# A change to a kernel

A Trainium2 kernel in raw Bass. Each change is traced through the code before it is run; then its result is given, and at the end why.

## The inputs

From the reference program:

~~~python
kernel_name = 'mk_prb_d1_jaxref_r8_3a9162'
~~~

The reference program's inputs, by name, type and shape:

~~~text
L0_attn_x: float32 [8, 512, 128]
L0_attn_norm_w: float32 [128]
L0_attn_in_proj_w: float32 [512, 128]
L0_attn_conv_w: float32 [256, 1, 4]
L0_attn_conv_b: float32 [256]
L0_attn_x_proj_w: float32 [40, 256]
L0_attn_dt_proj_w: float32 [256, 8]
L0_attn_dt_proj_b: float32 [256]
L0_attn_A_log: float32 [256, 16]
L0_attn_D_param: float32 [256]
L0_attn_out_proj_w: float32 [128, 256]
L0_ffn_w_router: float32 [8, 128]
L0_ffn_w_gate: float32 [8, 128, 352]
L0_ffn_w_up: float32 [8, 128, 352]
L0_ffn_w_down: float32 [8, 352, 128]
~~~

## The kernel

This version passes the check below. Parts that the changes do not touch are left out, as marked.

~~~python
import numpy as np
import concourse.bass as bass
from concourse import mybir
from contextlib import ExitStack
FP32 = mybir.dt.float32
FP16 = mybir.dt.float16
# ... lines 7 to 13 stand in the diff
    HW = H + 2
    TT = T // P
    NT = NB * TT
# ... lines 17 to 23 stand in the diff
    FS = F // NF
    FW = F - (NF - 1) * FS
    FN = [FS] * (NF - 1) + [FW]
    NJ = 72
# ... lines 28 to 30 left out
    NW = 4
# ... lines 32 to 34 left out
    RMS_EPS = float(np.finfo(np.float32).eps)
    ST_ROOT, ST_NORM = 6, 13
# ... lines 37 to 40 left out
    with ctx:
        def sb(name, shape, dt=FP32):
            return ctx.enter_context(nc.sbuf_tensor(name, shape, dt))
        def sem(name):
            return ctx.enter_context(nc.semaphore(name))
        id_sb = sb("id_sb", [P, P])
        rank_sb = sb("rank_sb", [P, E])
        nw_sb = sb("nw_sb", [P, 1])
        wk_sb = sb("wk_sb", [P, K, C])
        wz_sb = sb("wz_sb", [P, C])
        cb_sb = sb("cb_sb", [P, NH])
        xp_sb = sb("xp_sb", [P, NH, R + 2 * S])
        dtw_full = sb("dtw_sb", [2 * S + R, C])
        dtw_sb = dtw_full[2 * S:2 * S + R, :]
        dd_sb = sb("dd_sb", [P, NH, P])
        dtb_sb = sb("dtb_sb", [P, NH])
# ... lines 57 to 77 left out
        which = sb("which", [P, NJ])
# ... lines 79 to 106 left out
        u_sb = [sb(f"u_sb{i}", [P, NH, T]) for i in range(3)]
        zs_sb = sb("zs_sb", [P, NH, T])
        delta = [sb(f"delta{i}", [P, NH, T]) for i in range(2)]
        du = [sb(f"du{i}", [P, NH, T]) for i in range(2)]
        bct_full = sb("bct_full", [P, T])
        bct = bct_full[0:2 * S + R, :]
        du_t = sb("du_t", [P, 2, T])
        sign_sb = sb("sign_sb", [P, 3])
        cbh_sb = sb("cbh_sb", [P, NH])
        bc_sb = [sb(f"bc_sb{i}", [P, TT, 2 * S]) for i in range(2)]
        sp_m = sb("sp_m", [P, NH, T])
        sp_y = sb("sp_y", [P, NH, T])
        sp_e = sb("sp_e", [P, NH, T])
        sp_d = sb("sp_d", [P, NH, T])
        dbu = [sb(f"dbu{i}", [P, NH, T]) for i in range(2)]
        dbuT = [v[:, :, :].rearrange("p h t -> p (h t)").rearrange("p (t c) -> p t c", c=C) for v in dbu]
        duT = du_t[:, :, :].rearrange("p h t -> p (h t)").rearrange("p (t c) -> p t c", c=C)
        da = [sb(f"da{i}", [P, NH, T]) for i in range(ND)]
        h_sb = [sb(f"h_sb{i}", [P, NH, T]) for i in range(2)]
        g_sb = sb("g_sb", [P, NH, T])
        by_time = lambda v: v[:, :, :].rearrange("p h t -> p (h t)").rearrange("p (t c) -> p t c", c=C)
        y_sb, y_end = by_time(g_sb), by_time(delta[0])
        b_ring = [xn_all[:, :, :].rearrange("p n h -> p (n h)")[:, i * CH * T:(i + 1) * CH * T].rearrange("p (s t) -> p s t", t=T)
# ... lines 130 to 137 stand in the diff
        count = wgu_sb[2][:, NT * E:NT * E + E]
        tkey = wgu_sb[0][0:1, 0:NJ * E].rearrange("p (j e) -> p j e", e=E)
        red4 = wgu_sb[1][:, 512:512 + NT * 4].rearrange("p (n e) -> p n e", e=4)
        red2 = wgu_sb[1][:, 640:640 + NT * 2].rearrange("p (n e) -> p n e", e=2)
# ... lines 142 to 148 left out
        yg = [pair(xh_flat[:, i * 2 * T:(i + 1) * 2 * T]) for i in range(3)]
# ... lines 150 to 152 left out
        assert NH * C == T and K == TT
        bank = [ctx.enter_context(nc.psum_tensor(f"bank{i}", [P, 512], FP32)) for i in range(8)]
        DBU = bank[0:2]
        XD = bank[5]
        HT = [bank[2 + q][:, :].rearrange("p (a c) -> p a c", a=2) for q in range(2)]
        YB = bank[2:4]
        FB = bank[4:6]
        GB, UB = bank[6], bank[7]
# ... lines 161 to 167 stand in the diff
                   exp_rt x_pad acc_w g_mm u_mm bct_rdy dbu_p row_mm dbu_0 b_st b_in0 b_in1 c_in0 c_in1
                   br_mm dbu_rdy da_rdy h_rdy p_rdy acc_mm y_out dd_rdy xc_mm x_th x_half u_rdy v_mm
                   v_out bc_mm bc_rdy z_mm z_rdy z_one o_ev sp_exp sp_ln sp_rem sp_w sp_sum z_th delta_rdy du_rdy
                   dut_mm dut_rdy yb_mm g_rdy o_mm o_rdy o_out""".split()
# ... lines 172 to 230 left out
        own = [delta[1][:, 0:2, :], du[1][:, 0:2, :], g_sb[:, 0:2, :], u_sb[2][:, 0:2, :]]
        def turned(b):
            return b in (0, NB - 2, NB - 1)
# ... lines 234 to 240 stand in the diff
            for i, (n0, n1) in enumerate(XP):
                if i == 1:
                    sp.wait_ge(s["in_first"], FIRST)
                sp.dma_start(x_sb[:, n0:n1, :], x_v[:, n0:n1, :]).then_inc(s[f"in_x{i}"], 16)
            for dst, src_of in ((dtw_sb, dt_proj), (wr_sb[:, :], w_router), (xp_sb[:, :, :], x_proj),
                                (a_sb[:, :, :], a_log), (rank_sb[:, :], rank8), (before_sb[:, :], before), (tri_sb[:, :, :], tri),
                                (lanes_sb[:, :], lanes), (lanes16_sb[:, :], lanes16), (d_sb[:, :], d_par), (wo_sb[:, :, :], w_out)):
                sp.dma_start(dst, src_of).then_inc(s["in_rest"], 16)
            def rows_kept(i):
                sp.wait_ge(s["xn_w"], (i + 1) * NT // 2)
                sp.wait_ge(s["wt_set"], 2)
                n = NT // 2
                sp.dma_start(xn_rows[bass.ds(i * n * P, n * P), :].rearrange("(n p) h -> p n h", p=P),
                             xn_all[:, i * n:(i + 1) * n, :]).then_inc(s[f"xn_o{i}"], 16)
            def store(j):
                wait(sp, "ys_rdy", j + 1)
                sp.dma_start(y_slots[bass.ds(j * P, P), :], ys[j % 2][:, :]).then_inc(s[f"ys_out{j % 2}"], 16)
            def weights(j):
                wait(sp, "dn_mm", j - NW + 1)
                i = j % NW
                e = sp.value_load(texp[0:1, bass.ds(j, 1)], min_val=0, max_val=E - 1)
                sp.dma_start(wgu_sb[i][:, :], w_gu[bass.ds(e, 1), :, :].rearrange("a p f -> p (a f)")).then_inc(s[f"w_in{i}"], 16)
                sp.dma_start(wd_sb[i][:, :, :].rearrange("p c h -> p (c h)"),
                             w_dn[bass.ds(e, 1), :, :].rearrange("a p f -> p (a f)")).then_inc(s[f"w_in{i}"], 16)
            sp.wait_ge(s["ones"], 1)
            def rows_out(b):
                sp.wait_ge(s["bct_rdy"], b + 1)
                sp.dma_start(b_rows[bass.ds(b * 2 * S, 2 * S), :], bct_full[0:2 * S, :]).then_inc(s["b_st"], 16)
            def rows_in(b, c):
                if c == 0:
                    sp.wait_ge(s["b_st"], 16 * (b + 1))
                m = (b - 1) * (S // CH) + c
                wait(sp, "dbu_p", pooled_before(S + CH * (m - 1)))
                sp.dma_start(b_ring[c % 2], b_rows[bass.ds(b * 2 * S + c * CH, CH), :].rearrange("(a s) t -> a (s t)", a=1).to_broadcast([P, CH * T])).then_inc(s[f"b_in{c % 2}"], 16)
            def spread_rows(dst, row, n):
                src_of = b_rows[bass.ds(row, n), :].rearrange("(a s) t -> a (s t)", a=1).to_broadcast([P, n * T])
                return sp.dma_start(dst, src_of)
            def out_rows_in(b, c):
                wait(sp, "p_rdy", 2 * S * b + 2 * CH * (c - 1) if b else 0)
                spread_rows(c_ring[c % 2], b * 2 * S + S + c * CH, CH).then_inc(s[f"c_in{c % 2}"], 16)
# ... lines 281 to 287 stand in the diff
                    out_rows_in(b, 1 + k // 4)
                if b < NB - 1:
                    if k == 4:
# ... lines 291 to 309 left out
            sp.wait_ge(s["xh_pe"], 4)
            out_rows_in(0, 2)
            rows_out(1)
            sp.wait_ge(s["xh_pe"], NB)
# ... lines 314 to 316 left out
            sp.wait_ge(s["acc_w"], NB)
            sp.wait_ge(s["xn_o0"], 16)
            rows_in(1, 0)
            sp.wait_ge(s["xn_o1"], 16)
            rows_in(1, 1)
            out_rows_in(1, 0)
            sp.wait_ge(s["texp_rdy"], 1)
# ... lines 324 to 328 left out
            for b in (5, 0, 1, 2, 6, 3, 4):
                if b in (5, 6):
                    sp.wait_ge(s["o_rdy"], b + 1)
                elif b in SUMMED:
                    sp.wait_ge(s["comb"], b + 1)
                else:
                    sp.wait_ge(s[f"both{b}"], 16 * TT)
                sp.dma_start(out_v[:, b * TT:(b + 1) * TT, :], acc[:, b * TT:(b + 1) * TT, :]).then_inc(s["o_out"], 16)
            for i in range(2):
                wait(sp, "o_rdy", NB + i)
                n = (NB - 1) * TT + 2 * i
                sp.dma_start(out_v[:, n:n + 2, :], acc[:, n:n + 2, :]).then_inc(s["o_out"], 16)
            sp.wait_ge(s["o_out"], 16 * (NB + 1))
        def raise_sum(eng, ops, b, hf):
            eng.wait_ge(s["sp_exp"], 2 * b + hf + 1)
            ops.tensor_tensor(sp_m[:, hf, :], sp_m[:, hf, :], sp_y[:, hf, :], ALU.add).then_inc(s["sp_sum"], 1)
        def correct(eng, ops, b, hf):
            eng.wait_ge(s["sp_corr"], b)
            eng.wait_ge(s["sp_sum"], 2 * b + hf + 1)
            ops.tensor_tensor(sp_m[:, hf, :], sp_m[:, hf, :], sp_e[:, hf, :], ALU.subtract).then_inc(s["sp_rem"], 1)
        def remainder(eng, ops, b, halves=(0, 1)):
            for hf in halves:
                raise_sum(eng, ops, b, hf)
            for hf in halves:
                correct(eng, ops, b, hf)
        def softplus(eng, ops, b, q, halves=(0, 1)):
            eng.wait_ge(s["sp_ln"], b + 2)
# ... lines 356 to 358 left out
            for hf in halves:
                eng.wait_ge(s["sp_rem"], 2 * b + hf + 1)
                ops.tensor_tensor(delta[q][:, hf, :], sp_d[:, hf, :], sp_m[:, hf, :], ALU.add).then_inc(s["delta_rdy"], 1)
        def input_scale(eng, ops, b, q, halves=(0, 1)):
            if b == 2:
                eng.wait_ge(s["dut_mm"], 2)
            for hf in halves:
                eng.wait_ge(s["delta_rdy"], 2 * b + hf + 1)
# ... lines 367 to 374 stand in the diff
                act.wait_ge(s["st"], n)
                nc.scalar.activation(both[1][:, :, sl], both[0][:, :, sl], ACT.Sqrt).then_inc(s["rms_rt"], 1)
            def xh_out(b):
                act.wait_ge(s["xh_pe"], b + 1)
                nc.scalar.activation(xhT[:, b, K - 1:], XHB[:, :], ACT.Copy).then_inc(s["xhT_c"], 1)
            def totals_out():
                act.wait_ge(s["tot_mm"], 1)
                nc.scalar.activation(totc[:, :], LGB[:, 0:2], ACT.Copy).then_inc(s["tot_out"], 1)
            def ranks_out():
                act.wait_ge(s["rk_mm"], 1)
                nc.scalar.activation(wgu_sb[2][:, 0:NT * E + E], LGB[:, 0:NT * E + E], ACT.Copy).then_inc(s["rk_out"], 1)
# ... lines 386 to 392 stand in the diff
                i = IN_SBUF.index(n)
                for hf in range(NH):
                    if i >= ND:
# ... lines 396 to 398 left out
                    nc.scalar.activation(da_of(n)[:, hf, :], delta[b % 2][:, hf, :], ACT.Exp,
                                         scale=a_sb[:, hf, k:k + 1]).then_inc(s["da_rdy"], 1)
            def decay_bank(n, hf):
# ... lines 402 to 408 left out
                nc.scalar.activation(bank_of(b, m)[:, :], delta[b % 2][:, hf, :], ACT.Exp,
                                     scale=a_sb[:, hf, k:k + 1]).then_inc(s["da_rdy"], 1)
            def scaled(n):
# ... lines 412 to 421 left out
                for t in range(TT):
                    last = nc.scalar.activation(dbuT[k % 2][:, t, :], duT[:, t, :], ACT.Copy,
                                                scale=bc_sb[q][:, t, k:k + 1])
                last.then_inc(s["dbuT_a"], 1)
            def input_turned(i):
                if i == 1:
                    act.wait_ge(s["o_rdy"], 5)
                for c in range(2):
                    act.wait_ge(s["dut_mm"], 2 * i + c + 1)
                    at = bank[2 + c] if i == 0 else FB[1 - c]
                    nc.scalar.activation(duT[:, 2 * c:2 * c + 2, :], at[:, :].rearrange("p (a c) -> p a c", a=2),
                                         ACT.Copy).then_inc(s["dut_rdy"], 1)
# ... lines 434 to 536 left out
            def z_gate(b, k):
# ... lines 538 to 548 left out
                nc.scalar.activation(zs_sb[:, hf, :], z_bank(b)[:, :], ACT.Tanh, scale=0.5).then_inc(s["z_th"], 1)
                if 0 < b < 6:
                    act.wait_ge(s["z_th"], 2 * b + i + 1)
                    nc.scalar.activation(zs_sb[:, hf, :], zs_sb[:, hf, :], ACT.Identity, bias=sign_sb[:, 0:1]).then_inc(s["z_one"], 1)
            def projected(b):
                act.wait_ge(s["o_mm"], b + 1)
                act.wait_ge(s["z_rdy"], 2 * b + 3)
                nc.scalar.activation(du_t[:, 1, :], FB[0][:, :], ACT.Copy).then_inc(s["o_ev"], 1)
            def y_evac(b):
                last = (b + 1) * S if b < NB - 1 else (NB - 1) * S + TURNED + 1
                for i in range(2):
                    wait(act, "acc_mm", 2 * last - 1 + i)
                    at = y_sb if b < NB - 1 else y_end
                    nc.scalar.activation(at[:, 2 * i:2 * i + 2, :], HT[i], ACT.Copy).then_inc(s["y_out"], 1)
            def slots_out(j):
                act.wait_ge(s["xt_mm"], j + 1)
                wait(act, "u_mm", j - 1)
                nc.scalar.activation(xT[j % 2][:, :], XD[:, 0:P], ACT.Copy).then_inc(s["xt_rdy"], 1)
# ... lines 567 to 569 left out
                nc.scalar.activation(wts[:, j:j + 1], at[:, H + 1:H + 2], ACT.Identity, bias=at[:, H:H + 1],
                                     scale=second[:, j:j + 1]).then_inc(s["wt_rdy"], 1)
            def gate_out(j):
                act.wait_ge(s["g_mm"], j + 1)
                wait(act, "ga_rdy", j)
                nc.scalar.activation(th[:, :], GB[0:FW, 0:NF * P], ACT.Tanh, scale=0.5).then_inc(s["th_rdy"], 1)
            def out_out(j):
# ... lines 577 to 579 left out
                nc.scalar.activation(ys[j % 2][:, :], XD[:, P:P + H], ACT.Copy, scale=wts[:, j:j + 1]).then_inc(s["ys_rdy"], 1)
            def silu(c, hf):
                act.wait_ge(s["xc_mm"], 2 * c + hf + 1)
                if hf == 0:
                    act.wait_ge(s["in_late"], 32)
                nc.scalar.activation(u_sb[c % 3][:, hf, :], FB[hf][:, :], ACT.Silu,
                                     bias=cb_sb[:, hf:hf + 1]).then_inc(s["u_rdy"], 1)
            def half_tanh(c, hf):
# ... lines 588 to 592 left out
                nc.scalar.activation(at, FB[0][:, :], ACT.Tanh, scale=0.5,
                                     bias=cbh_sb[:, hf:hf + 1]).then_inc(s["x_th"], 1)
                act.wait_ge(s["x_th"], 2 * (c - 1) + hf + 1)
                nc.scalar.activation(at, at, ACT.Identity, scale=0.5, bias=sign_sb[:, 2:3]).then_inc(s["x_half"], 1)
            def rows(c):
                act.wait_ge(s["br_mm"], c + 1)
                wait(act, "b_st", 16 * c)
                nc.scalar.activation(bct, FB[0][0:2 * S + R, :], ACT.Copy).then_inc(s["bct_rdy"], 1)
            def magnitudes(c, hf):
# ... lines 602 to 604 left out
                at = FB[0 if c else hf]
                if c:
                    nc.scalar.activation(sp_m[:, hf, :], at[:, :], ACT.Relu, bias=dtb_sb[:, hf:hf + 1])
                nc.scalar.activation(sp_y[:, hf, :], at[:, :], ACT.Abs, bias=dtb_sb[:, hf:hf + 1]).then_inc(s["v_out"], 1)
            def vanishing(c, hf):
                act.wait_ge(s["v_out"], 2 * c + hf + 1)
                nc.scalar.activation(sp_y[:, hf, :], sp_y[:, hf, :], ACT.Exp, scale=-1.0).then_inc(s["sp_exp"], 1)
            def rounded(c):
                act.wait_ge(s["sp_exp"], 2 * c + 2)
                nc.scalar.activation(sp_d[:, :, :], sp_y[:, :, :], ACT.Identity, bias=sign_sb[:, 0:1]).then_inc(s["sp_w"], 1)
            def corrected(c):
                act.wait_ge(s["sp_w"], c)
                nc.scalar.activation(sp_e[:, :, :], sp_d[:, :, :], ACT.Identity, bias=sign_sb[:, 1:2]).then_inc(s["sp_corr"], 1)
            def logarithm(c):
                act.wait_ge(s["sp_corr"], c)
                nc.scalar.activation(sp_d[:, :, :], sp_d[:, :, :], ACT.Ln).then_inc(s["sp_ln"], 1)
            def columns(c):
                act.wait_ge(s["bc_mm"], 1 + max(c - 5, 0))
# ... lines 623 to 630 stand in the diff
            act.wait_ge(s["in_rest"], REST)
            nc.scalar.activation(a_sb[:, :, :], a_sb[:, :, :], ACT.Exp).then_inc(s["a_ready"], 1)
            rows(0)
            xh_out(1)
# ... lines 635 to 647 stand in the diff
            half_tanh(1, 0)
            input_turned(0)
            scaled(1)
            decay(1)
            xh_out(3)
            for k in range(S):
                step0(k)
            for b in range(1, NB):
                for k in range(S):
# ... lines 657 to 665 stand in the diff
            for i, v in enumerate((1.0, -1.0, 0.5)):
# ... lines 667 to 685 stand in the diff
            nc.gpsimd.tensor_scalar(wo_sb[:, :, :], wo_sb[:, :, :], 0.5, 1.0, ALU.mult, ALU.mult).then_inc(s["w_scaled"], 1)
            for hf in range(NH):
                nc.gpsimd.tensor_scalar(dd_sb[:, hf, :], id_sb[:, :], d_sb[:, hf:hf + 1], 1.0, ALU.mult, ALU.mult).then_inc(s["dd_rdy"], 1)
            for b in range(NB):
                pool.wait_ge(s["xh_w"], b * TT + TT)
# ... lines 691 to 698 left out
            def tree(dst, v, t4, t2, op):
                rt(nc.gpsimd.tensor_tensor(t4, v[:, :, 0:4], v[:, :, 4:8], op))
                rt(nc.gpsimd.tensor_tensor(t2, t4[:, :, 0:2], t4[:, :, 2:4], op))
                rt(nc.gpsimd.tensor_tensor(dst, t2[:, :, 0], t2[:, :, 1], op))
            pool.wait_ge(s["oh_out"], 1)
            nc.gpsimd.tensor_tensor(sel[:, :, :], oh1, oh2, ALU.add).then_inc(s["sel_rdy"], 1)
            rt(nc.gpsimd.tensor_tensor(kk[:, :], m2[:, :], m1[:, :], ALU.subtract))
            nc.gpsimd.tensor_tensor(kk[:, :], kk[:, :], irms[:, :], ALU.mult).then_inc(s["top_rdy"], 1)
# ... lines 707 to 709 left out
            pool.wait_ge(s["ones"], 6)
            e0, e1 = [v[:, E:] for v in ends]
            rt(nc.gpsimd.tensor_scalar(tiles[:, :], count, 63.5, 1.0 / P, ALU.add, ALU.mult))
# ... lines 713 to 718 left out
            rt(nc.gpsimd.tensor_tensor(base[:, :], e1, tiles[:, :], ALU.subtract))
            rt(nc.gpsimd.tensor_scalar(base[:, :], base[:, :], float(P), 0.0, ALU.mult, ALU.add))
            rt(nc.gpsimd.tensor_tensor(rank, rank, base[:, :].unsqueeze(1).to_broadcast([P, NT, E]), ALU.add))
            for c, oh in enumerate((oh1, oh2)):
                rt(nc.gpsimd.tensor_tensor(key, oh, rank, ALU.mult))
# ... lines 724 to 745 left out
            def scaled(n):
# ... lines 747 to 753 left out
                nc.gpsimd.tensor_tensor(dbu[k % 2][:, :, :], du[b % 2][:, :, :],
                                        b_ring[c % 2][:, k % CH, :].unsqueeze(1).to_broadcast([P, NH, T]),
                                        ALU.mult).then_inc(s["dbu_p"], 1)
# ... lines 757 to 770 left out
            def gate_z(b, i):
                hf = 1 - i
                pool.wait_ge(s["z_one"], 2 * b - 1 + i)
                nc.gpsimd.tensor_tensor(zs_sb[:, hf, :], zs_sb[:, hf, :], du_t[:, hf, :], ALU.mult).then_inc(s["z_rdy"], 1)
# ... lines 775 to 830 left out
        def _(dve):
            cnt = [0]
            def st(ins):
                cnt[0] += 1
                ins.then_inc(s["st"], 1)
                dve.wait_ge(s["st"], cnt[0])
# ... lines 837 to 863 left out
            def rows_normed(n0, n1):
                for n in range(n0, n1):
                    nc.vector.tensor_scalar(xh_all[:, n, :], x_sb[:, n, :], mean[:, n:n + 1], sxh[:, n:n + 1],
                                            ALU.subtract, ALU.mult).then_inc(s["xh_w"], 1)
            def choices():
                bcast = lambda v: v[:, :].unsqueeze(2).to_broadcast([P, NT, E])
                ranks = rank_sb[:, :].unsqueeze(1).to_broadcast([P, NT, E])
                dve.wait_ge(s["in_rest"], REST)
                dve.wait_ge(s["lgmm"], NT)
                st(nc.vector.tensor_copy(lg, LGB[:, 0:NT * E].rearrange("p (n e) -> p n e", e=E)))
                for m, oh in ((m1, oh1), (m2, oh2)):
# ... lines 875 to 878 left out
                    last = nc.vector.tensor_tensor(oh, bcast(kk), ranks, ALU.is_equal)
# ... lines 880 to 882 left out
                last.then_inc(s["oh_out"], 1)
            def weights():
# ... lines 885 to 889 left out
                for i, p in enumerate((p1, p2)):
                    nc.vector.tensor_scalar(xn_all[:, :, H + i], p[:, :], 0.5, None, ALU.mult).then_inc(s["wt_set"], 1)
            def one_hots(g):
# ... lines 893 to 901 left out
                nc.vector.tensor_tensor(hi_val[i][:, :, :], hi_val[i][:, :, :], spread(val[:, v0:v0 + NG8], NJ), ALU.mult).then_inc(s["hi_rdy"], 1)
            def sources():
# ... lines 904 to 907 left out
                nc.vector.scalar_tensor_tensor(src[:, 0:NJ], which[:, :], 2048.0, wts, ALU.add, ALU.subtract).then_inc(s["src_rdy"], 1)
# ... lines 909 to 917 left out
            def scan(b, k, hf):
# ... lines 919 to 934 left out
                nc.vector.tensor_tensor_scan(at, da_of(n)[:, hf, :] if n in IN_SBUF else at, inp, 0.0,
                                             ALU.mult, ALU.add).then_inc(s["h_rdy"], 1)
            def product(b, k, hf):
# ... lines 938 to 949 left out
                nc.vector.tensor_tensor(h_sb[k % 2][:, hf, :], bank_of(b, 2 * k + hf)[:, :], row, ALU.mult).then_inc(s["p_rdy"], 1)
            def gate(b):
# ... lines 952 to 954 left out
                for hf in range(NH):
                    nc.vector.tensor_tensor(g_sb[:, hf, :], zs_sb[:, hf, :], YB[hf][:, :], ALU.mult).then_inc(s["g_rdy"], 1)
            def unit(c, hf):
                dve.wait_ge(s["x_half"], 2 * (c - 1) + hf + 1)
                at = u_sb[c % 3][:, hf, :]
                nc.vector.scalar_tensor_tensor(at, FB[0][:, :], cb_sb[:, hf:hf + 1], at,
                                               ALU.add, ALU.mult).then_inc(s["u_rdy"], 1)
# ... lines 962 to 966 left out
            def first_product(j):
                dve.wait_ge(s["th_rdy"], j + 1)
                wait(dve, "hid_rdy", j)
                nc.vector.scalar_tensor_tensor(ga[:, :], th[:, :], 1.0, GB[0:FW, 0:NF * P], ALU.add, ALU.mult).then_inc(s["ga_rdy"], 1)
            def second_product(j):
# ... lines 972 to 974 left out
                nc.vector.tensor_tensor(hid[j % 2][:, :], ga[:, :], UB[0:FW, 0:NF * P], ALU.mult).then_inc(s["hid_rdy"], 1)
# ... lines 976 to 1031 left out
                    combine(COMBINE_AT[b * S + k])
            def z_gate(b, k):
                i, hf = z_turn(b, k), z_step(b)[k]
                wait(dve, "z_rdy", 2 * b + i)
# ... lines 1036 to 1055 stand in the diff
                nc.vector.tensor_tensor(delta[0][:, hf, :], sp_e[:, hf, :], sp_m[:, hf, :], ALU.add).then_inc(s["delta_rdy"], 1)
# ... lines 1057 to 1069 stand in the diff
            first_step(1)
            input_scale(dve, nc.vector, 0, 0, (1,))
            dve.wait_ge(s["row_mm"], 1)
            first_input(0)
# ... lines 1074 to 1081 left out
            for hf in range(NH):
                wait(dve, "acc_mm", 2 * S * (b + 1) - 1 + hf)
                dve.wait_ge(s["z_rdy"], 2 * b + 2)
                nc.vector.tensor_tensor(g_sb[:, hf, :], zs_sb[:, hf, :], YB[hf][:, :], ALU.mult).then_inc(s["g_rdy"], 1)
# ... lines 1086 to 1091 left out
        def _(pe):
            MM = nc.tensor.matmul
            wk_flat = wk_sb[:, :, :].rearrange("p k c -> p (k c)")
            def keep(at, start=True):
                MM(at, id_sb[:, :], wk_flat[:, 0:at.shape[1]], start=start, stop=True, skip_group_check=True)
            def xh_turn(b):
                if b > 0:
                    pe.wait_ge(s["xhT_c"], b)
                for t in range(TT):
                    pe.wait_ge(s["xh_w"], b * TT + t + 1)
                    last = nc.tensor.transpose(XHB[:, t * P:(t + 1) * P], xh_all[:, b * TT + t, :], id_sb[:, :])
                last.then_inc(s["xh_pe"], 1)
# ... lines 1104 to 1108 left out
            def totals():
                pe.wait_ge(s["sel_rdy"], 1)
                pe.wait_ge(s["ones"], 1)
                for i in range(2):
                    last = MM(LGB[:, i:i + 1], sel_v[:, i * P:(i + 1) * P], one_sb[:, :], start=True, stop=True)
                last.then_inc(s["tot_mm"], 1)
            def ranking():
# ... lines 1116 to 1120 left out
                for i in range(2):
                    last = MM(LGB[:, NT * E:NT * E + E], col(i), tri_sb[:, i, NT * E:], start=(i == 0), stop=(i == 1))
                last.then_inc(s["rk_mm"], 1)
# ... lines 1124 to 1131 left out
            def dbu_turn(b, k, halves=(0, 1)):
                n = b * S + k
                pe.wait_ge(s["dbuT_a"], turned_before(n) + 1)
                for hf in halves:
                    wait(pe, "p_rdy", freed(b, 2 * k + hf))
                    at = bank_of(b, 2 * k + hf)
                    for t in range(TT):
                        last = nc.tensor.transpose(at[:, t * P:(t + 1) * P], dbuT[k % 2][:, t, hf * P:(hf + 1) * P], id_sb[:, :])
                    last.then_inc(s["dbu_rdy"], 1)
            def input_turn(b, q):
# ... lines 1142 to 1150 left out
                for i in range(2):
                    for t in (2 * i, 2 * i + 1):
                        for hf in range(NH):
                            at = FB[1 - i] if b else bank[2 + i]
                            last = nc.tensor.transpose(at[:, (t % 2) * C + hf * P:(t % 2) * C + (hf + 1) * P],
                                                       du[q][:, hf, t * P:(t + 1) * P], id_sb[:, :])
                    last.then_inc(s["dut_mm"], 1)
            def accumulate(n):
                b, k = n // S, n % S
                if b == NB - 1 and k > TURNED:
                    for hf in range(NH):
                        wait(pe, "p_rdy", 2 * n + hf + 1)
                        MM(YB[hf][:, :], id_sb[:, :], h_sb[k % 2][:, hf, :], start=False, stop=(k == S - 1),
# ... lines 1164 to 1168 left out
                for i in range(2):
                    for t in (2 * i, 2 * i + 1):
                        for hf in range(NH):
                            last = MM(HT[i][:, t % 2, hf * P:(hf + 1) * P], h_sb[k % 2][:, hf, t * P:(t + 1) * P], id_sb[:, :],
                                      is_transpose=True, start=(k == 0 and t % 2 == 0 and hf == 0), stop=(k == S - 1),
                                      skip_group_check=True)
                    last.then_inc(s["acc_mm"], 1)
            def skip(b, banks=(0, 1)):
                if b == 0:
                    pe.wait_ge(s["dd_rdy"], NH)
                for i in banks:
                    for t in (2 * i, 2 * i + 1):
                        for hf in range(NH):
                            last = MM(HT[i][:, t % 2, hf * P:(hf + 1) * P], u_sb[b % 3][:, hf, t * P:(t + 1) * P], dd_sb[:, hf, :],
                                      start=False, stop=False, skip_group_check=True)
            def conv(c, hf, taps):
                at = FB[hf if c == 0 else 0]
                if 0 in taps:
# ... lines 1187 to 1193 stand in the diff
                        pe.wait_ge(s["o_ev"], c - 2)
                    elif c > 2:
                        pe.wait_ge(s["z_th"], 2 * c - 2)
                    if c == 0 and hf == 0:
# ... lines 1198 to 1204 stand in the diff
                        last.then_inc(s["xc_mm"], 1)
            def rows(c):
                pe.wait_ge(s["u_rdy"], 2 * c + 2)
                if c == 0:
                    pe.wait_ge(s["in_rest"], REST)
# ... lines 1210 to 1213 left out
                for hf in range(NH):
                    last = MM(FB[0][0:2 * S + R, :], xp_sb[:, hf, :], u_sb[c % 3][:, hf, :], start=(hf == 0), stop=(hf == 1))
                last.then_inc(s["br_mm"], 1)
            def steps_mm(c, hf):
                pe.wait_ge(s["bct_rdy"], c + 1)
                if c and hf:
                    pe.wait_ge(s["v_out"], 2 * c + 1)
                MM(FB[0 if c else hf][:, :], dtw_sb[:, hf * P:(hf + 1) * P], bct_full[2 * S:2 * S + R, :],
                   start=True, stop=True).then_inc(s["v_mm"], 1)
            def columns(c):
# ... lines 1224 to 1230 stand in the diff
                    pe.wait_ge(s["z_rdy"], 2 * c)
                for t in range(TT):
                    last = nc.tensor.transpose(FB[c in (0, 6)][:, t * P:(t + 1) * P], bct_full[:, t * P:(t + 1) * P], id_sb[:, :])
                last.then_inc(s["bc_mm"], 1)
            def z_mm(b, k):
                i, hf = z_turn(b, k + 1), z_step(b)[k + 1]
                if i and 0 < b < 6:
                    pe.wait_ge(s["z_th"], 2 * b + 1)
                elif i:
                    pe.wait_ge(s["z_rdy"], 2 * b + 1)
# ... lines 1241 to 1246 stand in the diff
                        pe.wait_ge(s["dut_rdy"], 6)
                MM(z_bank(b)[:, :], wz_sb[:, hf * P:(hf + 1) * P], xhT[:, b, K - 1:], start=True,
                   stop=True).then_inc(s["z_mm"], 1)
            def y_turn(b):
                pe.wait_ge(s["y_out"], 2 * b + 2)
                at = y_sb if b < NB - 1 else y_end
                for hf in range(NH):
                    for t in range(TT):
                        last = MM(YB[hf][:, t * P:(t + 1) * P], at[:, t, hf * P:(hf + 1) * P], id_sb[:, :], is_transpose=True,
                                  start=(t == 0), stop=(b < NB - 1), skip_group_check=True)
                    last.then_inc(s["yb_mm"], 1)
            def part(b, c):
# ... lines 1259 to 1269 left out
                last = MM((GB, UB)[i % 2][:, :], id_sb[:, :], yg[i % 4][:, c, :], start=(c == 0), stop=(c == 1 and b < 5),
                          skip_group_check=True)
                if c:
                    last.then_inc(s["part_mm"], 1)
            def last_parts(c):
# ... lines 1275 to 1279 left out
                for h in range(2):
                    MM((GB, UB)[h][:, 0:2 * H], id_sb[:, :], yg[i % 4][:, c, 2 * h * H:2 * (h + 1) * H], start=(c == 0), stop=False,
                       skip_group_check=True)
            def project(b, at, half=None):
                pe.wait_ge(s["g_rdy"], 2 * b + 2)
                for t in range(TT) if half is None else (2 * half, 2 * half + 1):
                    for hf in range(NH):
                        last = MM(at[:, t * H:(t + 1) * H], g_sb[:, hf, t * P:(t + 1) * P], wo_sb[:, hf, :],
                                  start=(hf == 0 and half is None), stop=(hf == 1), skip_group_check=True)
                if half != 0:
                    last.then_inc(s["o_mm"], 1)
            def slots_turn(j):
# ... lines 1292 to 1296 left out
                nc.tensor.transpose(XD[:, 0:P], xs[j % NXS][:, 0:H], id_sb[:, :]).then_inc(s["xt_mm"], 1)
            def down(j):
# ... lines 1299 to 1301 left out
                for c in range(NF):
                    last = MM(XD[:, P:P + H], hid[j % 2][0:FN[c], c * P:(c + 1) * P], wd_sb[j % NW][0:FN[c], c, :], start=(c == 0), stop=(c == NF - 1))
                last.then_inc(s["dn_mm"], 1)
            def gate(j):
                pe.wait_ge(s["xt_rdy"], j + 1)
                pe.wait_ge(s[f"w_in{j % NW}"], 32 * (j // NW + 1))
                wait(pe, "ga_rdy", j)
                for c in range(NF):
                    last = MM(GB[0:FW, c * P:(c + 1) * P], wgu_sb[j % NW][:, c * FS:c * FS + FW], xT[j % 2][:, :], start=True, stop=True)
                last.then_inc(s["g_mm"], 1)
            def up(j):
                wait(pe, "hid_rdy", j)
                for c in range(NF):
                    last = MM(UB[0:FW, c * P:(c + 1) * P], wgu_sb[j % NW][:, F + c * FS:F + c * FS + FW], xT[j % 2][:, :], start=True, stop=True)
                last.then_inc(s["u_mm"], 1)
# ... lines 1317 to 1352 left out
            def step(b, k):
# ... lines 1354 to 1401 left out
                    keep(GB[:, 0:256 if g + 1 in BY_PE else 512])
                elif b == 7 and k in (1, 3, 5, 12):
                    pe.wait_ge(s["hid_rdy"], NJ)
# ... lines 1405 to 1414 stand in the diff
                    part(b0, c)
                if b == NB - 1 and k in (13, 14):
# ... lines 1417 to 1425 stand in the diff
                conv(0, hf, range(K - 1, -1, -1))
            rows(0)
            xh_turn(1)
# ... lines 1429 to 1431 left out
            MM(bank[0][:, :], id_sb[0:2 * S, 0:1].to_broadcast([2 * S, P]), bct_full[0:2 * S, :],
# ... lines 1433 to 1441 left out
            keep(LGB[:, 2 * C - 2 * H + 2 * E:])
# ... lines 1443 to 1448 left out
            for hf in range(NH):
                pe.wait_ge(s["g_rdy"], 2 * (NB - 1) + hf + 1)
                for i in range(2):
                    for t in (2 * i, 2 * i + 1):
                        last = MM((GB, UB)[i][:, (t % 2) * H:(t % 2 + 1) * H], g_sb[:, hf, t * P:(t + 1) * P], wo_sb[:, hf, :],
# ... lines 1454 to 1460 stand in the diff
           L0_ffn_w_router, L0_ffn_w_gate, L0_ffn_w_up, L0_ffn_w_down):
    import concourse.bacc as bacc
    from concourse.bass_utils import run_bass_kernel_spmd
    def halves(a):
        a = np.asarray(a)
        return a.reshape(2, 128, -1).transpose(1, 0, 2)
    def thirds(a):
        a = np.asarray(a)
        out = np.zeros((8, 128, 3, 128), a.dtype)
        for c in range(3):
            n = 117 + (c == 2)
            out[:, 0:n, c] = a[:, 117 * c:117 * c + n]
        return out.reshape(8, 128, 384)
    token = np.arange(128)[:, None] + 128 * np.arange(32)[None, :]
# ... lines 1475 to 1482 stand in the diff
        "dt_b": halves(L0_attn_dt_proj_b)[:, :, 0],
        "a_log": halves(L0_attn_A_log),
        "d_par": halves(L0_attn_D_param)[:, :, 0],
        "w_out": halves(np.asarray(L0_attn_out_proj_w).T),
        "w_router": np.asarray(L0_ffn_w_router).T,
        "w_gu": np.concatenate([np.asarray(L0_ffn_w_gate), np.asarray(L0_ffn_w_up)], axis=2),
        "w_dn": thirds(L0_ffn_w_down),
        "ident": np.eye(128, dtype=np.float32),
        "rank8": np.tile(8.0 - np.arange(8, dtype=np.float32), (128, 1)),
        "before": np.triu(np.ones((128, 128), np.float32), 1),
        "tri": np.concatenate([np.kron(np.triu(np.ones((32, 32)), 1), np.eye(8)), np.tile(np.eye(8), (32, 1))],
                              axis=1).astype(np.float32).reshape(2, 128, 264).transpose(1, 0, 2),
        "lanes": np.arange(72, dtype=np.float32).reshape(1, 72),
        "lanes16": np.concatenate([np.tile(np.repeat(np.arange(128), 8), (128, 1)), np.tile(np.repeat(np.arange(72), 8), (128, 1)),
                                   token - 2048 + (token >= 2048)], axis=1).astype(np.float16),
# ... lines 1498 to 1500 left out
    for name in _IN:
        a = np.ascontiguousarray(arrays[name])
        sent[f"in_{name}"] = a
        args.append(nc.dram_tensor(f"in_{name}", a.shape, mybir.dt.from_np(a.dtype), kind="ExternalInput").ap())
# ... lines 1505 to 1507 left out
    b_rows = nc.dram_tensor("b_rows", (8 * 32, 512), FP32, kind="Internal").ap()
    build(nc, *args, xn_rows, y_slots, b_rows, out)
    r = run_bass_kernel_spmd(nc, [sent], core_ids=[0])
    return r.results[0]["out"].reshape(8, 512, 128)
~~~

## The check

Each version is built for the chip and then run in the instruction-level simulator with its race detector on. The run must end, and the outputs must be finite and agree with the reference within bounds. A version can fail by a data race, a semaphore race, a deadlock, NaN or inf, wrong values, a read of memory that it has not written, or a refusal by the build. The simulator fills memory that was never written with NaN and refuses most reads of bytes that still belong to an earlier tile. The race detector takes semaphore waits and drains, with what follows from them, as order. Queue order serves between TensorE's matmuls and transposes, except in the row-tile case below; on another engine it does not order a compute instruction's write after an earlier compute instruction's read, whatever the distance. It also counts as data races, when nothing orders them, two engines on one PSUM bank and 32-partition quadrant, reads included; two matmuls from different row tiles of one tiling mode into one bank and quadrant; and two Pool instructions in which different Q7 cores both read or both write the same 16 partitions, the cores being counted from each operand's start partition. A wait on an engine's compute instruction covers its earlier compute instructions. Most reads of SBUF or PSUM bytes last written under another tensor's name are refused, padding included.

## Change 1, to the kernel above

~~~diff
--- before.py
+++ after.py
@@ -7,7 +7,7 @@
 ALU = mybir.AluOpType
 ACT = mybir.ActivationFunctionType
 AX = mybir.AxisListType
-def build(nc, x, norm_w, w_in, conv_w, conv_b, x_proj, dt_proj, dt_b, a_log, d_par, w_out,
+def build(nc, x, norm_w, w_x, w_z, conv_w, conv_b, x_proj, dt_proj, dt_b, a_log, d_par, w_out,
           w_router, w_gu, w_dn, ident, rank8, before, tri, lanes, lanes16, xn_rows, y_slots, b_rows, out):
     P = 128
     NB, T, H = 8, 512, 128
@@ -17,7 +17,7 @@
     NH = 2
     C = NH * P
     S = 16
-    K = conv_w.shape[0]
+    K = conv_w.shape[2]
     R = dt_proj.shape[0]
     E, F = w_gu.shape[0], w_gu.shape[2] // 2
     NF = 3
@@ -130,8 +130,9 @@
                   for i in range(2)]
         c_ring = [xh_all[:, :, :].rearrange("p n h -> p (n h)")[:, i * CH * T:(i + 1) * CH * T].rearrange("p (s t) -> p s t", t=T)
                   for i in range(2)]
-        win_sb = sp_e[:, 0, :]
-        cw_sb = y_sb[:, :, :]
+        wx_sb = sp_e[:, 0, 0:C].rearrange("p (g h) -> p g h", g=NH)
+        cw_sb = sp_e[:, 1, 0:NH * K].rearrange("p (g k) -> p g k", g=NH)
+        tap_sb = sp_y[:, :, :].rearrange("p g t -> p (g t)").rearrange("p (k c) -> p k c", c=C)
         part_of = lambda i: wgu_sb[i // 2][:, (i % 2) * NT * E:(i % 2 + 1) * NT * E].rearrange("p (n e) -> p n e", e=E)
         lg, key, oh1, oh2 = [part_of(i) for i in range(4)]
         rank = wgu_sb[2][:, 0:NT * E].rearrange("p (n e) -> p n e", e=E)
@@ -161,7 +162,7 @@
         DAB2, DAB3 = (bank[0], bank[1]), (bank[0], bank[1], bank[5])
         XHB, LGB, MAP = bank[6], bank[7], bank[6]
         z_bank = lambda b: FB[0] if b else UB
-        names = """in_taps in_first in_late in_rest sp_relu sp_one c_own0 c_own1 c_own2 c_own3 in_x0 in_x1 in_x2 in_x3 w_in0 w_in1 w_in2 w_in3 w_scaled ones rk_mm xs_in0 xs_in1
+        names = """in_wx in_z taps_rdy taps_mm wk_rdy in_first in_late in_rest sp_relu0 sp_relu1 sp_one c_own0 c_own1 c_own2 c_own3 in_x0 in_x1 in_x2 in_x3 w_in0 w_in1 w_in2 w_in3 w_scaled ones rk_mm xs_in0 xs_in1
                    xs_in2 xs_in3 xs_in4 wt_set which_rdy wt_rdy xn_o0 xn_o1 xt_mm xt_rdy th_rdy ga_rdy hid_rdy dn_mm ys_rdy ys_out0 ys_out1 first0
                    first1 first2 first3 first4 first5 first6 first7 both0 both1 both2 both3 both4 both5 both6 both7 part_mm comb dbuT_a sp_corr a_ready stats_bn st rms_rt xn_w xh_w
                    xh_pe xhT_c lgmm oh_out rt top_rdy sel_rdy tot_mm tot_out rk_out slot_rdy texp_rdy lohi_rdy lo_rdy hi_set hi_rdy map_mm src_rdy
@@ -234,7 +235,7 @@
         block = ctx.enter_context(nc.Block())
         x_v = x.rearrange("(n p) h -> p n h", p=P)
         out_v = out.rearrange("(n p) h -> p n h", p=P)
-        FIRST, REST = 16 * 3, 16 * 11
+        FIRST, REST = 16 * 2, 16 * 11
         XP = ((0, 4), (4, 12), (12, 22), (22, 32))
         @block.sync
         def _(sp):
@@ -281,7 +282,6 @@
             def own_rows(i):
                 if i == 0:
                     sp.wait_ge(s["b_st"], 16)
-                    sp.wait_ge(s["w_scaled"], 5)
                 spread_rows(own[i].rearrange("p s t -> p (s t)"), S + 2 * i, 2).then_inc(s[f"c_own{i}"], 16)
             def step(b, k):
                 if k in (1, 4, 8):
@@ -367,8 +367,11 @@
                 ops.tensor_tensor(du[q][:, hf, :], delta[q][:, hf, :], u_sb[b % 3][:, hf, :], ALU.mult).then_inc(s["du_rdy"], 1)
         @block.scalar
         def _(act):
-            for dst, src_of in ((win_sb[:, :], w_in), (nw_sb[:, :], norm_w), (id_sb[:, :], ident)):
+            for dst, src_of in ((wx_sb, w_x), (cw_sb, conv_w)):
+                act.dma_start(dst, src_of).then_inc(s["in_wx"], 16)
+            for dst, src_of in ((id_sb[:, :], ident), (nw_sb[:, :], norm_w)):
                 act.dma_start(dst, src_of).then_inc(s["in_first"], 16)
+            act.dma_start(wz_sb[:, :], w_z).then_inc(s["in_z"], 16)
             for dst, src_of in ((cb_sb[:, :], conv_b), (dtb_sb[:, :], dt_b)):
                 act.dma_start(dst, src_of).then_inc(s["in_late"], 16)
             def root(n, sl):
@@ -386,7 +389,22 @@
             def spread_choices():
                 act.wait_ge(s["top_rdy"], 1)
                 nc.scalar.activation(p2[:, :], kk[:, :], ACT.Exp).then_inc(s["exp_rt"], 1)
+            def tap(k):
+                for hf in range(NH):
+                    nc.scalar.activation(tap_sb[:, k, hf * P:(hf + 1) * P], wx_sb[:, hf, :], ACT.Copy,
+                                         scale=cw_sb[:, hf, k:k + 1]).then_inc(s["taps_rdy"], 1)
+            def taps_out(i):
+                act.wait_ge(s["in_first"], FIRST)
+                act.wait_ge(s["taps_mm"], 2 - i)
+                nc.scalar.activation(wk_sb[:, 2 * i:2 * i + 2, :], bank[2 + i][:, :].rearrange("p (a c) -> p a c", a=2),
+                                     ACT.Copy, scale=nw_sb[:, 0:1]).then_inc(s["wk_rdy"], 1)
+            nc.scalar.preload_act_table_set("sqrt_and_others")
+            act.wait_ge(s["in_wx"], 32)
+            for k in range(K - 1, -1, -1):
+                tap(k)
             root(ST_ROOT, slice(0, TT))
+            taps_out(1)
+            taps_out(0)
             xh_out(0)
             def decay(n):
                 b, k = n // S, n % S
@@ -623,8 +641,8 @@
                 nc.scalar.activation(bc_sb[c % 2][:, :, :], FB[c in (0, 6)][:, :].rearrange("p (t c) -> p t c", t=TT)[:, :, 0:2 * S],
                                      ACT.Copy).then_inc(s["bc_rdy"], 1)
             def first_logarithm(hf):
-                act.wait_ge(s["sp_one"], hf + 1)
-                nc.scalar.activation(sp_e[:, hf, :], sp_d[:, hf, :], ACT.Ln).then_inc(s["sp_ln"], 1)
+                act.wait_ge(s["sp_exp"], hf + 1)
+                nc.scalar.activation(sp_e[:, hf, :], sp_y[:, hf, :], ACT.Ln, bias=1.0).then_inc(s["sp_ln"], 1)
             root(ST_NORM + ST_ROOT, slice(TT, NT))
             silu(0, 0)
             silu(0, 1)
@@ -635,13 +653,13 @@
             for hf in range(NH):
                 magnitudes(0, hf)
                 vanishing(0, hf)
+            nc.scalar.activation(sp_m[:, 0, :], FB[0][:, :], ACT.Relu, bias=dtb_sb[:, 0:1]).then_inc(s["sp_relu0"], 1)
+            first_logarithm(0)
+            first_logarithm(1)
             xh_out(2)
             nc.scalar.activation(cbh_sb[:, :], cb_sb[:, :], ACT.Copy, scale=0.5)
             act.wait_ge(s["a_ready"], 1)
             nc.scalar.activation(a_sb[:, :, :], a_sb[:, :, :], ACT.Copy, scale=-1.0).then_inc(s["a_ready"], 1)
-            act.wait_ge(s["w_scaled"], 6)
-            first_logarithm(0)
-            first_logarithm(1)
             columns(0)
             act.wait_ge(s["a_ready"], 2)
             decay(0)
@@ -657,9 +675,6 @@
                     step(b, k)
         @block.gpsimd
         def _(pool):
-            with nc.allow_non_contiguous_dma(reason="taps over all partitions"):
-                pool.dma_start(cw_sb[:, :, :].rearrange("p k c -> p (k c)"),
-                               conv_w.rearrange("(a k) c -> a (k c)", a=1).to_broadcast([P, K * C])).then_inc(s["in_taps"], 16)
             nc.gpsimd.memset(xhT[:, :, 0:K - 1], 0.0).then_inc(s["x_pad"], 1)
             nc.gpsimd.memset(bct_full[:, :], 0.0).then_inc(s["x_pad"], 1)
             nc.gpsimd.memset(one_sb[:, :], 1.0).then_inc(s["ones"], 1)
@@ -667,19 +682,15 @@
                 nc.gpsimd.memset(sign_sb[:, i:i + 1], v).then_inc(s["ones"], 1)
             for i in range(2):
                 nc.gpsimd.memset(ends[i][:, 0:E], 0.0).then_inc(s["ones"], 1)
-            pool.wait_ge(s["in_first"], FIRST)
-            pool.wait_ge(s["in_taps"], 16)
-            nc.gpsimd.tensor_scalar(wk_sb[:, 0, :], win_sb[:, 0:C], nw_sb[:, 0:1], 1.0, ALU.mult, ALU.mult).then_inc(s["w_scaled"], 1)
-            pool.wait_ge(s["w_scaled"], 1)
-            for k in range(K - 1, -1, -1):
-                nc.gpsimd.tensor_tensor(wk_sb[:, k, :], wk_sb[:, 0, :], cw_sb[:, k, :], ALU.mult).then_inc(s["w_scaled"], 1)
-            nc.gpsimd.tensor_scalar(wz_sb[:, :], win_sb[:, C:2 * C], nw_sb[:, 0:1], 1.0, ALU.mult, ALU.mult).then_inc(s["w_scaled"], 1)
             def normal(n0, n1):
                 for n in range(n0, n1):
                     nc.gpsimd.tensor_scalar(xn_all[:, n, 0:H], x_sb[:, n, :], mean[:, n:n + 1], rstd[:, n:n + 1],
                                             ALU.subtract, ALU.mult).then_inc(s["xn_w"], 1)
-            pool.wait_ge(s["st"], ST_NORM)
+            pool.wait_ge(s["xh_w"], TT)
             normal(0, TT)
+            pool.wait_ge(s["in_first"], FIRST)
+            pool.wait_ge(s["in_z"], 16)
+            nc.gpsimd.tensor_scalar(wz_sb[:, :], wz_sb[:, :], nw_sb[:, 0:1], 1.0, ALU.mult, ALU.mult).then_inc(s["w_scaled"], 1)
             pool.wait_ge(s["st"], 2 * ST_NORM)
             normal(TT, NT)
             pool.wait_ge(s["in_rest"], REST)
@@ -1036,20 +1047,20 @@
                 dve.wait_ge(s["z_th"], 2 * b + i + 1)
                 nc.vector.scalar_tensor_tensor(zs_sb[:, hf, :], zs_sb[:, hf, :], 1.0, z_bank(b)[:, :], ALU.add,
                                                ALU.mult).then_inc(s["z_rdy"], 1)
-            def relu(hf):
-                dve.wait_ge(s["v_out"], hf + 1)
-                nc.vector.tensor_scalar(sp_m[:, hf, :], FB[hf][:, :], dtb_sb[:, hf:hf + 1], 0.0, ALU.add, ALU.max).then_inc(s["sp_relu"], 1)
+            def second_relu():
+                dve.wait_ge(s["v_out"], 2)
+                nc.vector.tensor_scalar(sp_m[:, 1, :], FB[1][:, :], dtb_sb[:, 1:2], 0.0, ALU.add, ALU.max).then_inc(s["sp_relu1"], 1)
             def one_more(hf):
                 dve.wait_ge(s["sp_exp"], hf + 1)
                 nc.vector.tensor_scalar(sp_d[:, hf, :], sp_y[:, hf, :], 1.0, None, ALU.add).then_inc(s["sp_one"], 1)
             def lost(hf):
                 dve.wait_ge(s["sp_one"], hf + 1)
-                nc.vector.scalar_tensor_tensor(sp_y[:, hf, :], sp_d[:, hf, :], -1.0, sp_y[:, hf, :],
+                nc.vector.scalar_tensor_tensor(sp_d[:, hf, :], sp_d[:, hf, :], -1.0, sp_y[:, hf, :],
                                                ALU.add, ALU.subtract).then_inc(s["sp_sum"], 1)
             def regained(hf):
                 dve.wait_ge(s["sp_sum"], hf + 1)
-                dve.wait_ge(s["sp_relu"], hf + 1)
-                nc.vector.tensor_tensor(sp_m[:, hf, :], sp_m[:, hf, :], sp_y[:, hf, :], ALU.subtract).then_inc(s["sp_rem"], 1)
+                dve.wait_ge(s[f"sp_relu{hf}"], 1)
+                nc.vector.tensor_tensor(sp_m[:, hf, :], sp_m[:, hf, :], sp_d[:, hf, :], ALU.subtract).then_inc(s["sp_rem"], 1)
             def first_step(hf):
                 dve.wait_ge(s["sp_ln"], hf + 1)
                 dve.wait_ge(s["sp_rem"], hf + 1)
@@ -1057,13 +1068,12 @@
             def first_input(hf):
                 dve.wait_ge(s["du_rdy"], hf + 1)
                 nc.vector.tensor_tensor(dbu[0][:, hf, :], du[0][:, hf, :], bank[0][:, :], ALU.mult).then_inc(s["dbu_0"], 1)
-            relu(0)
             one_more(0)
             lost(0)
-            relu(1)
             one_more(1)
+            lost(1)
             regained(0)
-            lost(1)
+            second_relu()
             first_step(0)
             input_scale(dve, nc.vector, 0, 0, (0,))
             regained(1)
@@ -1187,7 +1197,7 @@
                     if c in (1, 2) and hf:
                         pe.wait_ge(s["u_rdy"], 2 * c + 1)
                     elif c == 1:
-                        pe.wait_ge(s["sp_relu"], 1)
+                        pe.wait_ge(s["sp_relu0"], 1)
                     elif c == 2:
                         pe.wait_ge(s["v_out"], 2 * c)
                     elif c > 2 and hf:
@@ -1198,7 +1208,7 @@
                         pe.wait_ge(s["x_pad"], 2)
                 for tap in taps:
                     if c == 0 and hf == 0:
-                        pe.wait_ge(s["w_scaled"], 1 + K - tap)
+                        pe.wait_ge(s["wk_rdy"], 2 - tap // 2)
                     last = MM(at[:, :], wk_sb[:, tap, hf * P:(hf + 1) * P], xhT[:, c, tap:tap + T],
                               start=(tap == taps[0] if c == 0 else tap == 0), stop=(tap == taps[-1] if c == 0 else tap == K - 1))
                     if tap == (0 if c == 0 else K - 1):
@@ -1224,7 +1234,7 @@
                 pe.wait_ge(s["bct_rdy"], c + 1)
                 pe.wait_ge(s["v_out"], 2 * c + 2)
                 if c == 0:
-                    pe.wait_ge(s["sp_relu"], 2)
+                    pe.wait_ge(s["sp_relu1"], 1)
                 elif c == 6:
                     pe.wait_ge(s["ys_rdy"], NJ)
                 elif c:
@@ -1241,6 +1251,7 @@
                 else:
                     if b == 0:
                         pe.wait_ge(s["rk_out"], 1)
+                        pe.wait_ge(s["w_scaled"], 1)
                     elif b < NB - 1:
                         pe.wait_ge(s["v_out"], 2 * b + 4)
                     else:
@@ -1405,10 +1416,10 @@
                     pe.wait_ge(s["comb"], 3 if k > 8 else 1)
                     keep(UB[:, 0:256])
                 if b > 5 and k in (PROJECT_AT[b] - 1, PROJECT_AT[b]):
-                    pe.wait_ge(s["w_scaled"], 7)
+                    pe.wait_ge(s["w_scaled"], 2)
                     project(b - 1, GB, k - PROJECT_AT[b] + 1)
                 elif k == PROJECT_AT[b]:
-                    pe.wait_ge(s["w_scaled"], 7)
+                    pe.wait_ge(s["w_scaled"], 2)
                     pe.wait_ge(s["u_rdy"], 2 * (b + 2) + 1)
                     project(b - 1, FB[0])
                 for b0, c in SUM_AT.get(g, ()):
@@ -1417,9 +1428,18 @@
                     last_parts(k - 13)
                 if k + 1 in z_step(b):
                     z_mm(b, k)
+            def taps_turn(k):
+                for hf in range(NH):
+                    pe.wait_ge(s["taps_rdy"], 2 * (K - 1 - k) + hf + 1)
+                    last = nc.tensor.transpose(bank[2 + k // 2][:, (k % 2) * C + hf * P:(k % 2) * C + (hf + 1) * P],
+                                               tap_sb[:, k, hf * P:(hf + 1) * P], id_sb[:, :])
+                if k % 2 == 0:
+                    last.then_inc(s["taps_mm"], 1)
             pe.wait_ge(s["in_first"], FIRST)
+            for k in range(K - 1, -1, -1):
+                taps_turn(k)
             for i in range(3):
-                MM(LGB[:, :], id_sb[:, :], win_sb[:, :], start=True, stop=True)
+                MM(LGB[:, :], id_sb[:, :], tap_sb[:, 0:2, :], start=True, stop=True)
             xh_turn(0)
             pe.wait_ge(s["xhT_c"], 1)
             for hf in range(NH):
@@ -1454,7 +1474,7 @@
                                   start=False, stop=(hf == NH - 1), skip_group_check=True)
                     if hf == NH - 1:
                         last.then_inc(s["o_mm"], 1)
-_IN = ["x", "norm_w", "w_in", "conv_w", "conv_b", "x_proj", "dt_proj", "dt_b", "a_log", "d_par", "w_out",
+_IN = ["x", "norm_w", "w_x", "w_z", "conv_w", "conv_b", "x_proj", "dt_proj", "dt_b", "a_log", "d_par", "w_out",
        "w_router", "w_gu", "w_dn", "ident", "rank8", "before", "tri", "lanes", "lanes16"]
 def kernel(L0_attn_x, L0_attn_norm_w, L0_attn_in_proj_w, L0_attn_conv_w, L0_attn_conv_b, L0_attn_x_proj_w,
            L0_attn_dt_proj_w, L0_attn_dt_proj_b, L0_attn_A_log, L0_attn_D_param, L0_attn_out_proj_w,
@@ -1475,8 +1495,9 @@
     arrays = {
         "x": np.asarray(L0_attn_x).reshape(4096, 128),
         "norm_w": np.asarray(L0_attn_norm_w).reshape(128, 1),
-        "w_in": np.asarray(L0_attn_in_proj_w).T,
-        "conv_w": np.asarray(L0_attn_conv_w)[:, 0, :].T,
+        "w_x": halves(np.asarray(L0_attn_in_proj_w)[:256]),
+        "w_z": np.asarray(L0_attn_in_proj_w)[256:].T,
+        "conv_w": halves(np.asarray(L0_attn_conv_w)[:, 0, :]),
         "conv_b": halves(L0_attn_conv_b)[:, :, 0],
         "x_proj": halves(np.roll(np.asarray(L0_attn_x_proj_w), -8, axis=0).T),
         "dt_proj": np.asarray(L0_attn_dt_proj_w).T,
~~~

### Trace

1. Hunks in order.
- Signature: `w_in` becomes `w_x, w_z`; `K = conv_w.shape[2]`.
- Views: `wx_sb` and `cw_sb` lie in `sp_e`, `tap_sb` in `sp_y`; `cw_sb` leaves `g_sb`.
- Semaphores: seven names added, `in_taps` and `sp_relu` gone; `FIRST` is 32.
- `own_rows` loses its `w_scaled` wait.
- ACT: five leading DMAs change to `w_x`, `conv_w`, `ident`, `norm_w`, `w_z` (`conv_b` and `dt_b` stay); `tap`, `taps_out` and a table preload are added.
- `first_logarithm` reads `sp_y` with `bias=1.0`; a Relu of half 0 moves to ACT; the logarithms move up.
- Pool: weight scaling shrinks to `wz_sb`; `normal(0, TT)` waits `xh_w`.
- DVE: `second_relu`, and `lost` writes `sp_d`.
- PE: waits renamed, `z_mm` waits `w_scaled`, `taps_turn` writes banks 2 and 3, and the dummy matmul reads `tap_sb`.
- Host arrays follow.

2. Shapes. `halves(in_proj[:256])` is [128,2,128], equal to `sp_e[:, 0, 0:256]` viewed (g h). `halves(conv_w[:,0,:])` is [128,2,4], so `shape[2]` = 4 = K, and `sp_e[:, 1, 0:8]` holds it. `tap_sb` needs 4·256 = 1024 columns and `sp_y` has 2·512. `w_z` is [128,256]. All are fp32 views of the same tensor names, so no foreign-name bytes arise.

3. DMA waits. `in_wx` receives 2·16 and ACT waits 32; `in_first` receives 2·16 and all waits take `FIRST` = 32; `in_z` 16 is waited by Pool. The Trainium skill on DMA says only the full count means landed data; every wait here is for the full total.

4. Tap loop. k=3: `taps_rdy` 1, 2; k=2: 3, 4; k=0: 7, 8. PE waits `2 * (K - 1 - k) + hf + 1`: 1, 2 for k=3, 5, 6 for k=1, 8 last. Bank `2 + k // 2`: k=3,2 go to bank 3, k=1,0 to bank 2, columns (k%2)·256 + hf·128. `taps_mm` rises after k=2 and k=0. `taps_out(1)` waits 1 and reads bank 3 while PE may write bank 2: separate banks. `taps_out(0)` waits 2 and reads bank 2. `wk_rdy` is 1 for taps 2,3 and 2 for taps 0,1; the `conv` wait `2 - tap // 2` gives 1,1,2,2 for taps 3,2,1,0. These match. Half 1 follows in PE order.

5. Value. A transpose turns [channel, h] into [h, channel]; channel scaling by `cw_sb[:, hf, k:k+1]` comes before and `nw_sb` per h after. The product equals the old one up to rounding. The half hf fills columns hf·128 on, as `conv` slices `wk_sb[:, tap, hf * P:...]`.

6. Does ACT overwrite `sp_e` and `sp_y` before earlier readers end? `first_logarithm` writes `sp_e` on the same engine that read it in `tap`, and queue order does not suffice. `tap` signals `taps_rdy`, PE waits 8 before its second `taps_mm`, and `taps_out(0)` waits `taps_mm` 2: closed. PE also reads `tap_sb[:, 0:2, :]` in the dummy matmul. `magnitudes` writes `sp_y` after PE's `v_mm`; its own wait is in left-out lines, but `rows(0)` waits on `bct`-side work from `br_mm`, a PE instruction later than the dummy, and ACT waits `br_mm` before `magnitudes`. Closed.

7. Start order. ACT runs taps, `root`, `taps_out(1)`, `taps_out(0)`, `xh_out(0)`. PE runs taps, dummy, `xh_turn(0)`, which needs `xh_w` after `root`. `taps_mm` comes before `xh_turn(0)`, so no cycle. Banks 2 and 3 are next written by `input_turn(0)`, behind the `wk_rdy` waits.

8. Half 0 Relu. ACT reads `FB[0]` (bank 4) after both `vanishing` calls; DVE `second_relu` reads `FB[1]` (bank 5) after `v_out` 2, when ACT has finished both banks' Abs. No shared bank. `conv(1, 0)` waits `sp_relu0` before overwriting bank 4; `columns(0)` waits `sp_relu1` before bank 5. `regained` waits `s[f"sp_relu{hf}"]`; separate names keep two engines' increments apart.

9. Softplus data. `Ln` uses `fma(sp_y, 1, 1)`, which rounds like `sp_d = sp_y + 1`. `lost` now writes the rounding error in `sp_d`, leaving `sp_y` intact for ACT's concurrent read, and `regained` subtracts `sp_d`. `lost` waits `sp_one` and `regained` waits `sp_sum`. DVE order: one 0, lost 0, one 1, lost 1, regained 0 needs `sp_sum` 1. Counts hold.

10. Is the later overwrite of `sp_y` and `sp_d` by chunk 1 ordered? ACT's `Ln` signals `sp_ln`, DVE waits it in `first_step`, and chunk 1's `unit` is a later DVE step whose `u_rdy` leads PE to `rows(1)` and `v_mm`. The placing of `unit` is left out, but the same chain guarded the old `sp_y` read in `regained`, and now covers `sp_d` too.

11. Pool. `normal(0, TT)` reads `mean`, `rstd` and `x_sb` after `xh_w` 4. The DVE waits each `st`; if `rows_normed` comes after the 13 steps, `rstd` is covered. That order stands in left-out lines. `wz_sb` is scaled in place after `in_first` and `in_z`; `z_mm(0)` first trip (i=0) waits `w_scaled` 1. `wo_sb` is now increment 2, and both `project` waits ask 2.

12. `own_rows(0)` targets `delta[1]`; the removed wait guarded taps once kept in `g_sb`, now unused there. That closes it.

13. Builder points: `bias=1.0` for `Ln` is an immediate, which the Trainium skill on ScalarE allows; the preload call and a [P,2,256] moving operand into 512 columns are plain 512-element forms. The skill does not say more on the call.

14. No fault stands. The riskiest access is the reuse of `sp_e` by `first_logarithm` after `tap`, closed by `act.wait_ge(s["taps_mm"], 2 - i)`. The residue is `rstd` behind `xh_w` and the builder calls. The forecast is a pass.

Verdict before the run: it passes the check (chance of passing: 79 in 100).

### Result

The version failed with a data race.

~~~text
RaceCondition: Single-core race (core 0)
READ(sign_sb) without proper synchronization with prior op WRITE(sign_sb) which is Pool instruction #10, but this READ is only synchronized with Pool instructions through #6.
Prior Instruction I-3772 :  PL Memset out=[dt.float32@sign_sb_set+2:[[3, 128], [1, 1]]] mode=Const constant=1056964608  update:S[ones]++1
Current Instruction I-1884 : ACT Activation wait:S[x_th]>=1 out=[dt.float32@u_sb1_set:[[1024, 128], [1, 512]]] in=[dt.float32@u_sb1_set:[[1024, 128], [1, 512]], dt.float32@sign_sb_set+2:[[3, 128], [1, 1]], 0.5, 0] func=ActivationFunctionType.Identity  update:S[x_half]++1
~~~

## Trying a fix

The ACT Identity in `half_tanh(1, 0)`, raising `x_half`, reads `sign_sb[:, 2:3]`. Pool instruction #10 writes that column with 0.5; ACT is ordered only through Pool #6, likely the second `x_pad` memset, reached through PE. Next come `one_sb` at #7 and the three sign columns at #8 to #10, so their `ones` counts are 1, 2, 3, 4. Before the change, `act.wait_ge(s["w_scaled"], 6)` covered these memsets; the change deleted it. `x_th` orders only ACT's own tanh. The repair must order ACT after `ones` 4. One wait before `half_tanh(1, 0)`, ACT's first printed `sign_sb` read, also covers later uses in `rounded`, `corrected` and `z_gate`; restoring the old count would never end, since `w_scaled` now reaches 2.

~~~diff
--- before.py
+++ after.py
@@ -664,4 +664,5 @@
             act.wait_ge(s["a_ready"], 2)
             decay(0)
+            act.wait_ge(s["ones"], 4)
             half_tanh(1, 0)
             input_turned(0)
~~~

Count 4 is the third sign memset, so the wait orders ACT behind every `sign_sb` write. The two later `ones` increments follow on the same engine and are safe. The memsets wait for nothing, hence no deadlock. The remaining risk is another order that the removed `w_scaled` waits supplied to left-out lines, or the moved softplus and `rstd` accesses; the printed lines show none. Chance of passing: 80 in 100.

The patched version passed the check.

The run confirms that the missing order was that of the `sign_sb` memsets before ACT, and that no second fault showed; the patched version was not run on a chip. Waiting for `ones` 4 cures the fault and asks for no more memsets than the three columns need. The wait holds back only ACT work from `half_tanh(1, 0)` on and gives up no part of the change.

## Why change 1 failed

The rule comes from the check: semaphore waits, and what follows from them, are order.

Before the change a second path also led from Pool to ACT. PE's `conv` waited on `w_scaled` tap by tap, those Pool increments came after the memsets, and `xc_mm` passed the order on to ACT in `silu`. Moving the tap scaling to ACT put `wk_rdy` in their place, and that count carries nothing of Pool's. What is left of Pool's order in that `conv` is `pe.wait_ge(s["x_pad"], 2)`, which reaches only the two memsets before those of `one_sb` and `sign_sb`.

The Trainium skill's architecture overview calls unsynchronised access to one memory a real hazard, so the missing order exists on a chip also. The memsets are early and the reader is far down ACT's queue, so a stale read there is unproven.

The trace in hindsight. Step 1 recorded that the logarithms "move up" and omitted the deleted line above them, `act.wait_ge(s["w_scaled"], 6)`. No step asked what that wait ordered on ACT. Step 4 checked the new `wk_rdy` waits only against the matmul's own operand `wk_sb`; it did not ask what else the replaced `w_scaled` waits had carried. Step 12 treated the one removed `w_scaled` wait that was noticed, in `own_rows`, and its conclusion about `g_sb` stands. Step 14's "No fault stands" is therefore false, and the access that it named as riskiest is not the one that raced.

The printed code showed the gap. No printed ACT wait of the failing version names `ones`, the semaphore that the Pool memset loop raises. PE's `totals` waits on `ones` for 1 only, which is the `one_sb` memset. The counts for `taps_rdy`, `taps_mm` and `wk_rdy` in step 4 are right.

To carry over. When work moves from one engine to another and its semaphore waits are deleted or renamed, list the earlier reads and writes of the old engine that those waits also ordered, small memset constants included, and find for each later access that conflicts with one of them a remaining chain of order that reaches it.
